# A change to a kernel

A Trainium2 kernel in raw Bass. Each change is traced through the code before it is run; then its result is given, and at the end why.

## The inputs

The reference program's inputs, by name, type and shape:

~~~text
x: float32 [1, 128, 256]
ctx_1024: float32 [1, 12544, 256]
fside_Bx16xSxS2_0: float32 [1, 16, 128, 12544]
mask_BxS2_bf1: bool [1, 12544]
L0_xattn_W_q: float32 [256, 256]
L0_xattn_W_k: float32 [256, 256]
L0_xattn_W_v: float32 [256, 256]
L0_attn_source_embedding: float32 [512, 256]
L0_attn_value_embedding: float32 [512, 256]
L0_attn_Wq: float32 [256, 1024]
L0_attn_bq: float32 [1024]
L0_attn_Wk: float32 [256, 1024]
L0_attn_bk: float32 [1024]
L0_attn_Wv: float32 [256, 1024]
L0_attn_bv: float32 [1024]
L0_attn_Wo: float32 [1024, 256]
L0_attn_bo: float32 [256]
L0_attn_ln_g: float32 [256]
L0_attn_ln_b: float32 [256]
L0_ffn_Wr: float32 [256, 8]
L0_ffn_Wg: float32 [8, 256, 512]
L0_ffn_Wu: float32 [8, 256, 512]
L0_ffn_Wd: float32 [8, 512, 256]
L0_ffn_Sg: float32 [256, 512]
L0_ffn_Su: float32 [256, 512]
L0_ffn_Sd: float32 [512, 256]
L1_xattn_Wq: float32 [256, 256]
L1_xattn_bq: float32 [256]
L1_xattn_Wk: float32 [256, 256]
L1_xattn_bk: float32 [256]
L1_xattn_Wv: float32 [256, 256]
L1_xattn_bv: float32 [256]
L1_xattn_Wo: float32 [256, 256]
L1_xattn_bo: float32 [256]
L1_attn_Win: float32 [256, 256]
L1_attn_bin_: float32 [256]
L1_attn_A_log: float32 [256, 64]
L1_attn_B: float32 [256, 64]
L1_attn_C: float32 [256, 64]
L1_attn_Dp: float32 [256]
L1_attn_dt: float32 [256]
L1_attn_Wout: float32 [256, 256]
L1_attn_bout: float32 [256]
L1_ffn_Wg: float32 [256, 8]
L1_ffn_bg: float32 [8]
L1_ffn_We: float32 [8, 256, 256]
L1_ffn_be: float32 [8, 256]
L2_xattn_Wq: float32 [256, 1024]
L2_xattn_Wk: float32 [256, 1024]
L2_xattn_Wv: float32 [256, 1024]
L2_xattn_Wo: float32 [1024, 256]
L2_attn_Wq: float32 [256, 16, 64]
L2_attn_Wkv_down: float32 [256, 64]
L2_attn_Wk_up: float32 [64, 16, 64]
L2_attn_Wv_up: float32 [64, 16, 64]
L2_attn_Wout: float32 [16, 64, 256]
L2_ffn_router_w: float32 [256, 16]
L2_ffn_router_b: float32 [16]
L2_ffn_w1: float32 [16, 256, 512]
L2_ffn_b1: float32 [16, 512]
L2_ffn_w2: float32 [16, 512, 256]
L2_ffn_b2: float32 [16, 256]
L3_xattn_Wq: float32 [256, 256]
L3_xattn_bq: float32 [256]
L3_xattn_Wk: float32 [256, 256]
L3_xattn_bk: float32 [256]
L3_xattn_Wv: float32 [256, 256]
L3_xattn_bv: float32 [256]
L3_xattn_Wo: float32 [256, 256]
L3_xattn_bo: float32 [256]
L3_attn_Wq: float32 [256, 256]
L3_attn_bq: float32 [256]
L3_attn_Wk: float32 [256, 256]
L3_attn_bk: float32 [256]
L3_attn_Wv: float32 [256, 256]
L3_attn_bv: float32 [256]
L3_attn_Wo: float32 [256, 256]
L3_attn_bo: float32 [256]
L3_ffn_Ws1: float32 [256, 1024]
L3_ffn_bs1: float32 [1024]
L3_ffn_Ws2: float32 [512, 256]
L3_ffn_bs2: float32 [256]
L3_ffn_We1: float32 [12, 256, 1536]
L3_ffn_be1: float32 [12, 1536]
L3_ffn_We2: float32 [12, 768, 256]
L3_ffn_be2: float32 [12, 256]
L3_ffn_Wr: float32 [256, 12]
L3_ffn_br: float32 [12]
~~~

## The kernel

This version passes the check below. Parts that the changes do not touch are left out, as marked.

~~~python
from contextlib import ExitStack, contextmanager
import numpy as np
import concourse.bass as bass
from concourse import mybir
F32 = mybir.dt.float32
BF16 = mybir.dt.bfloat16
U8 = mybir.dt.uint8
I32 = mybir.dt.int32
ALU = mybir.AluOpType
ACT = mybir.ActivationFunctionType
AX = mybir.AxisListType.X
P = 128
# ... lines 13 to 17 left out
GRP = 14
GC = CH // GRP
GW = GC * P
# ... lines 21 to 33 left out
    def sb(self, name, shape, dt=F32):
        return self.ctx.enter_context(self.nc.sbuf_tensor(f"{self.name}_{name}", list(shape), dt))
    def ps(self, name, shape, dt=F32):
# ... lines 37 to 44 left out
        ph = Phase(nc, ctx, name)
# ... lines 46 to 57 left out
def token_norm(nc, ph, com, xnT_ps, busy=18):
    stats, mv, rstd = ph.sb("stats", [P, 6]), ph.sb("mv", [P, 2]), ph.sb("rstd", [P, 1])
    norm_step, root_ready, xn_ready, xnT_in_psum, xnT_ready = (
        ph.sem(s) for s in ("norm_step", "root_ready", "xn_ready", "xnT_in_psum", "xnT_ready"))
# ... lines 62 to 86 left out
TURNS = 4
# ... lines 88 to 92 left out
        self.com, self.at = com, at
# ... lines 94 to 247 left out
class StateKernel:
    PER = 6
    def __init__(self, nc, ph, com, a):
        self.nc, self.com, self.a = nc, com, a
# ... lines 252 to 254 left out
        S = ph.sem
# ... lines 256 to 276 left out
    def scalar_front(self, act):
        act.wait_ge(self.loaded, 64)
        self.nc.scalar.activation(self.a_log[:, :, :], self.a_log[:, :, :], ACT.Exp, bias=0.0,
                                  scale=-1.0).then_inc(self.decay_ready, 1)
# ... lines 281 to 293 left out
    def scalar_step(self, act, g, i):
        act.wait_ge(self.k_step, g * self.n + i + 1)
        self.nc.scalar.activation(self.powers[i][:, :], self.steps[:, :], ACT.Exp, bias=0.0,
                                  scale=self.rate[:, i % KT, bass.ds(g * self.PER + i // KT, 1)]
# ... lines 298 to 326 left out
def prepare_context(nc, com, a, scr, stores):
    with phase(nc, "prep") as ph:
# ... lines 329 to 345 left out
        turn = ph.ps("turn", [P, TURNS, 512])
        work = ph.ps("work", [P, 2, 2, 512])
        norm_vector, norm_scalar, norm_tensor = token_norm(
            nc, ph, com, turn[:, 0, 0:D].rearrange("p (k n) -> p k n", k=KT), busy=0)
        S = ph.sem
# ... lines 351 to 379 left out
        def steps_at(e, g, i):
            if isinstance(g, int) and g < LATE:
                return []
            return [n for n in STEPS_AT[e].get(i, ()) if not isinstance(g, int) or n < LAST_STEPS]
        def done(e, g):
            if isinstance(g, int) and g <= LATE:
                return n_by[e] + g * n_short[e]
            return (g + 1) * n_by[e] - LATE * (n_by[e] - n_short[e])
        def filled(g):
            if isinstance(g, int) and g <= LATE:
# ... lines 390 to 397 left out
        def is_last(g):
            return isinstance(g, int) and g == GRP - 1
# ... lines 400 to 403 left out
        with nc.Block() as block:
# ... lines 405 to 475 left out
            def _(pe):
                norm_tensor(pe)
                def turn_weights(n):
                    for k in range(KT):
                        for o in range(KT):
                            last = nc.tensor.transpose(turn[:, bank_of[n], (k * KT + o) * P:(k * KT + o + 1) * P],
# ... lines 482 to 504 left out
                def turn_group(g):
                    pe.wait_ge(ctx_loaded, g * 16 + 16)
                    for t in range(TURNS):
                        pe.wait_ge(turn_copied["vs"[t % 2]], g * 2 + t // 2 + 1)
                        for j, (c, k) in enumerate(turns[4 * t:4 * t + 4]):
                            last = nc.tensor.transpose(turn[:, t, j * P:(j + 1) * P],
                                                       ctx_nat[:, c, k * P:(k + 1) * P], com.ident[:, :])
                        last.then_inc(turn_in_psum, 1)
                def group(g, plan):
                    for i, (what, j, _e) in enumerate(plan):
# ... lines 515 to 519 left out
                        elif isinstance(g, int) and 0 < g <= LATE:
                            b = len(short) + i - 2
                            e, before = short[b][2], done(short[b][2], g - 1) + rank(b)
                        elif isinstance(g, int) and g == 0:
# ... lines 524 to 530 left out
                        if what in ("s0", "k1", "k3"):
                            if isinstance(g, int) and g == 0 and what == "s0":
# ... lines 533 to 541 left out
                        elif what == "v2":
                            if isinstance(g, int) and g == 0:
# ... lines 544 to 558 left out
            def take_turned(eng, copy, g, ts, plan):
                last_block = plan[-1][1]
                for t in ts:
# ... lines 562 to 564 left out
                    if not (isinstance(g, int) and g == 0):
                        eng.wait_ge(work_full, filled(g) - (0 if last_block // 2 == t else 1))
                    n = 2 if t < 3 else 1
                    copy(ctxT[:, :, 2 * t * P:(2 * t + n) * P].rearrange("p k (c q) -> p c k q", q=P),
                         turn[:, t, 0:n * 2 * P].rearrange("p (c k q) -> p c k q", k=KT, q=P)
# ... lines 570 to 588 left out
            def _(dve):
                norm_vector(dve)
                def take_weights(n_i, n):
                    dve.wait_ge(wT_in_psum, n_i + 1)
                    if n in ("k1", "k3"):
                        for k in range(KT):
                            last = nc.vector.tensor_copy(wT[n][:, k, :].rearrange("p (e h) -> p h e", h=HEADS),
                                                         turn[:, bank_of[n], k * D:(k + 1) * D]
# ... lines 597 to 599 left out
                    nc.vector.tensor_copy(wT[n][:, :, :].rearrange("p k n -> p (k n)"),
                                          turn[:, bank_of[n], :]).then_inc(wT_ready, 1)
# ... lines 602 to 612 left out
                def group(g, plan):
# ... lines 614 to 620 left out
                    for i, (what, j, e) in enumerate(plan):
# ... lines 622 to 632 left out
                        if what == "s0":
                            nc.vector.tensor_reduce(com.mx0[:, bass.ds(g, 1)], w, mybir.AxisListType.XY, ALU.max)
# ... lines 635 to 637 left out
                        if isinstance(g, int) and g == 0 and nk == 0:
# ... lines 639 to 643 left out
                        else:
                            ins = nc.vector.scalar_tensor_tensor(
                                out=out, in0=w, scalar=bk["k3"][:, j:j + 1],
                                in1=mask[:, :].rearrange("p (b s) -> p b s", b=2), op0=ALU.add, op1=ALU.mult)
                        ins.then_inc(freed["v"], 1)
                        nk += 1
                        if isinstance(g, int) and g == LATE - 1 and i == FRONT_AT["v"]:
                            states.vector_front(dve)
                take_turned(dve, nc.vector.tensor_copy, 0, (0, 2), plan)
                each_group(dve, group)
                states.vector_end(dve)
            @block.scalar
            def _(act):
                norm_scalar(act)
                act.wait_ge(qfT_ready, 1)
                def group(g, plan):
                    nk = 0
                    for i, (what, j, e) in enumerate(plan):
                        if i == len(plan) - 1 and not is_last(g):
                            take_turned(act, nc.scalar.copy, g + 1, (1, 3), plan)
                        if e == "s":
                            take_values(act, nc.scalar.copy, g, what, j, i).then_inc(freed["s"], 1)
                            if isinstance(g, int) and g == LATE - 1 and i == FRONT_AT["s"]:
                                states.scalar_front(act)
                            if not isinstance(g, int) and i == 10:
                                act.wait_ge(states.rate_ready, KT)
                                act.wait_ge(states.steps_step, 3)
                            for step in steps_at("s", g, i):
                                states.scalar_step(act, g - LATE, step)
                        elif what in ("k1", "k3"):
                            parts = kparts[nk % 2]
                            act.wait_ge(parts_stored[nk % 2], (g * 2 + nk // 2 + 1) * 16 * N_COPIES)
                            act.wait_ge(freed["v"], done("v", g) + rank(i))
                            nc.scalar.copy(parts[:, 0, :], kf[nk % 2][:, :]).then_inc(hi_ready, 1)
                            act.wait_ge(rest_ready, g * 4 + nk + 1)
                            nc.scalar.copy(parts[:, 1, :], kf[nk % 2][:, :]).then_inc(mid_ready, 1)
                            nk += 1
                take_turned(act, nc.scalar.copy, 0, (1, 3), plan)
                each_group(act, group)
            @block.gpsimd
            def _(pool):
                nc.gpsimd.memset(ones_tile[:, :], 1.0).then_inc(ones_ready, 1)
                nc.gpsimd.memset(vst["v3"][:, :, :, 16:17], 1.0).then_inc(ones_set, 1)
                nc.gpsimd.memset(fill_value[:, :], high_parts(1e8)[2]).then_inc(ones_set, 1)
                for row in (2, 1):
                    pool.wait_ge(ones_set, 4 - row)
                    nc.gpsimd.affine_select(out=fill_value[:, :], in_=fill_value[:, :], compare_op=ALU.is_ge,
                                            fill=high_parts(1e8)[row - 1], base=-row, pattern=[[0, 1]],
                                            channel_multiplier=1).then_inc(ones_set, 1)
                states.on_pool(pool)
                with pool.Fori(0, GRP) as g:
                    for nk in range(4):
                        k, parts = kf[nk % 2], kparts[nk % 2]
                        pool.wait_ge(hi_ready, g * 4 + nk + 1)
                        nc.gpsimd.tensor_tensor(k[:, :], k[:, :], parts[:, 0, :], ALU.subtract).then_inc(rest_ready, 1)
                        pool.wait_ge(mid_ready, g * 4 + nk + 1)
                        nc.gpsimd.tensor_tensor(parts[:, 2, :], k[:, :], parts[:, 1, :],
                                                ALU.subtract).then_inc(parts_ready, 1)
def common(nc, ctx):
    class Shared:
        pass
    com, scr = Shared(), Shared()
    def sb(name, shape, dt=F32):
        return ctx.enter_context(nc.sbuf_tensor("all_" + name, shape, dt))
    com.x, com.xn, com.xnT = sb("x", [P, D]), sb("xn", [P, D]), sb("xnT", [P, KT, P])
    com.ident, com.identb = sb("ident", [P, P]), sb("identb", [P, P], BF16)
    com.root = sb("root", [P, 1])
    com.S, com.mx0 = sb("S", [P, SK]), sb("mx0", [P, GRP])
    com.k_rev = sb("k_rev", [P, KT, P])
    scr.ctxT = nc.dram_tensor("scratch_ctxT", [P, KT, SK], F32).ap()
    scr.fill = nc.dram_tensor("scratch_fill", [1, 6, SK], BF16).ap()
    scr.kstack = {n: nc.dram_tensor("scratch_" + n, [len(p), D, SK], BF16).ap() for n, p in PIECES.items()}
    scr.att1 = nc.dram_tensor("scratch_att1", [HEADS, P, 16], F32).ap()
    scr.v = {n: nc.dram_tensor("scratch_" + n, [HEADS, P, CH, w], F32).ap()
             for n, w in (("v1", 16), ("v2", 64), ("v3", 17))}
    return com, scr
R = 7
LAG = 3
def head_stream(nc, ph, com, heads, vw, att, v_src, q=None, k_half=None, k_loads=None, bias=None, ring=R, lag=LAG,
                by_vector=(1, 3, 5, 8, 10, 12), q_cur=None,
# ... lines 724 to 730 stand in the diff
    bank_of = [b % 3 for b in range(2 * GRP - 1)] + [1]
    user_before = [max(n for n in range(-2 * GRP, b) if bank_of[n] == bank_of[b]) for b in range(2 * GRP)]
    order = [GRP - 2, GRP - 1] + list(range(GRP - 2))
    key_pieces = ((GRP - 2, GRP), (0, GRP // 2), (GRP // 2, GRP - 2))
    last_chunks = ph.sb("last_chunks", [P, 2 * GW]) if heads > 1 else None
    def chunk_at(odd, c):
        if odd and c >= GRP - 2:
            return last_chunks[:, (c - GRP + 2) * GW:(c - GRP + 3) * GW]
        return com.S[:, c * GW:(c + 1) * GW]
    out_ps = ph.ps("out", [P, 512])
    sum_ps = out_ps[:, P:2 * P]
    tiles = P // vw // 2 if vw < 64 else P // vw if vw < P else 1
    if tiles > 1:
        out_parts, select = ph.sb("out_parts", [P, P]), ph.sb("select", [P, vw])
        parts_ready, summed, cleared = ph.sem("parts_ready"), ph.sem("summed"), ph.sem("cleared")
    if bias is not None:
        bias_tile = [ph.sb(f"bias{i}", [P, 2 * GW]) for i in range(GRP // 2)]
        bias_loaded = [ph.sem(f"bias_loaded{i}") for i in range(GRP // 2)]
    S = ph.sem
    scores_full, scores_taken, negmax_ready, max_step = (
        S("scores_full"), S("scores_taken"), S("negmax_ready"), S("max_step"))
    exp_done, turned, weighed, rowsum_taken, out_step, out_taken = (
        S(s) for s in ("exp_done", "turned", "weighed", "rowsum_taken", "out_step", "out_taken"))
    copied = {"v": S("copied_by_vector"), "s": S("copied_by_scalar")}
    k_loaded = [S(f"k_loaded{j}") for j in range(3)]
    v_loaded = [S(f"v_loaded{j}") for j in range(2 if heads > 1 else GRP)]
    held, held_by_vector = S("held"), S("held_by_vector")
    by = ["v" if c in by_vector else "s" for c in range(GRP)]
    n_by = {e: by.count(e) for e in "vs"}
    by_last = by if heads == 1 else ["s" if c % 3 == 2 else "v" for c in range(GRP)]
    def copier(h, c):
        return by_last[c] if isinstance(h, int) and h == heads - 1 else by[c]
    def copies_done(h, c):
        order = by_last if isinstance(h, int) and h == heads - 1 else by
        return (h + 1) * n_by[order[c]] + order[:c + 1].count(order[c])
    more_scores = scores_ps is not None
    class Run:
        pass
    run = Run()
    run.turned_ps, run.turned = turned_ps, turned
    run.exp_done, run.out_taken, run.scores_full, run.negmax = exp_done, out_taken, scores_full, negmax
    run.rowmax, run.negmax_ready, run.max_step = rowmax, negmax_ready, max_step
    def load_keys(sp, h, j, first):
        if k_loads is not None:
            if not first:
                last_used = order.index(key_pieces[j][1] - 1)
                hold(sp, held, scores_full, (h - 1) * 2 * GRP + 2 * last_used + 2)
            for dst, src in k_loads(h, j):
                sp.dma_start(dst, src).then_inc(k_loaded[j], 16)
    def load_bias(sp, h, i, first):
        if bias is not None:
            if not first:
                hold(sp, held, scores_taken, (h - 1) * 2 * GRP + 4 * (i + 1) + 2)
            sp.dma_start(bias_tile[i][:, :], bias(h, i)).then_inc(bias_loaded[i], 16)
    def load_values(sp, h, j, first):
        if not first:
            hold(sp, held, weighed, (h - 1) * GRP + GRP // 2 * (j + 1) + ring)
        if heads == 1:
            for at in range(GRP // 2):
                c = j * (GRP // 2) + at
                before_values(sp, c)
                sp.dma_start(v_half[j][:, at * GC:(at + 1) * GC, :], v_src(h, c)).then_inc(v_loaded[c], 16)
            return
        sp.dma_start(v_half[j][:, :, :], v_src(h, j)).then_inc(v_loaded[j], 16)
    def load_first_head(sp):
        load_keys(sp, 0, 0, True)
        load_bias(sp, 0, 0, True)
        load_keys(sp, 0, 1, True)
        for i in range(1, 4):
            load_bias(sp, 0, i, True)
        load_keys(sp, 0, 2, True)
        for i in range(4, GRP // 2):
            load_bias(sp, 0, i, True)
        load_keys(sp, 1, 0, False)
        load_bias(sp, 1, 0, False)
        load_bias(sp, 1, 1, False)
        load_keys(sp, 1, 1, False)
        load_bias(sp, 1, 2, False)
        load_values(sp, 0, 0, True)
        load_bias(sp, 1, 3, False)
        load_keys(sp, 1, 2, False)
        load_bias(sp, 1, 4, False)
        load_values(sp, 0, 1, True)
        for i in range(5, GRP // 2):
            load_bias(sp, 1, i, False)
    def load_head(sp, k, v, first=False):
        for i in range(GRP // 2):
            if k is not None:
                load_bias(sp, k, i, first)
                if i == 0:
                    load_keys(sp, k, 0, first)
                if i == 3:
                    load_keys(sp, k, 1, first)
                if i == 6:
                    load_keys(sp, k, 2, first)
            if v is not None:
                if i == 3:
                    load_values(sp, v, 0, first)
                if i == 6:
                    load_values(sp, v, 1, first)
    def on_sync(sp):
        sp.sem_inc(scores_taken, 2)
        sp.sem_inc(weighed, ring)
        sp.sem_inc(rowsum_taken, 1)
        sp.sem_inc(out_taken, 1)
        for e in "vs":
            sp.sem_inc(copied[e], n_by[e])
        if heads == 1:
            load_head(sp, 0, 0, True)
        else:
            load_first_head(sp)
            with sp.Fori(0, heads - 2) as h:
                load_head(sp, h + 2, h + 1)
            load_head(sp, None, heads - 1)
    n_k = len(k_loads(0, 0)) if k_loads is not None else 0
    def scores(pe, h, p):
        c = order[p]
        for j, (first_chunk, _) in enumerate(key_pieces):
# ... lines 849 to 855 stand in the diff
                             k_half[j][:, at * HB:(at + 1) * HB], start=True, stop=True).then_inc(scores_full, 1)
    def turn(pe, h, c, odd):
        pe.wait_ge(exp_done, h * GRP + c + 1)
        if c >= 2:
            pe.wait_ge(copied[copier(h, c - 2)], copies_done(h, c - 2))
        elif not (isinstance(h, int) and h == 0):
            pe.wait_ge(copied[copier(h - 1, c - 2 + GRP)], copies_done(h - 1, c - 2 + GRP))
        for i in range(GC):
            last = nc.tensor.transpose(turned_ps[c % 2][:, i * P:(i + 1) * P],
                                       chunk_at(odd, c)[:, i * P:(i + 1) * P], com.ident[:, :])
        last.then_inc(turned, 1)
    def weigh(pe, h, c):
        if heads == 1:
            pe.wait_ge(v_loaded[c], 16)
        elif c % (GRP // 2) == 0:
            pe.wait_ge(v_loaded[c // (GRP // 2)], h * 16 + 16)
        if c == 0:
            pe.wait_ge(out_taken, h + 1)
        pe.wait_ge(copied[copier(h, c)], copies_done(h, c))
        for i in range(GC):
            k = c * GC + i
            v = v_half[k // (CH // 2)][:, k % (CH // 2), :]
            if tiles > 1:
                at = k % tiles * (P // tiles)
                last = nc.tensor.matmul(out_ps[at:at + vw, 0:P], v, pT[c % ring][:, i * P:(i + 1) * P],
                                        start=(k < tiles), stop=(k >= CH - tiles))
                continue
            last = nc.tensor.matmul(out_ps[:, 0:vw], pT[c % ring][:, i * P:(i + 1) * P],
                                    v, start=(k == 0), stop=(k == CH - 1))
        last.then_inc(weighed, 1)
    def sum_tiles(pe, h):
        pe.wait_ge(parts_ready, h + 1)
        nc.tensor.matmul(sum_ps[:, 0:vw], out_parts[:, :], select[:, :], start=True, stop=True).then_inc(summed, 1)
# ... lines 889 to 897 stand in the diff
                sum_tiles(pe, h - 1)
        if beside is not None:
            beside(pe)
        if tiles > 1 and not following:
            sum_tiles(pe, h)
    def on_tensor(pe, before_scores=lambda pe, h: None, beside=None):
        if tiles > 1:
            pe.wait_ge(cleared, 1)
        if more_scores:
            before_scores(pe, 0)
            for c in range(GRP):
                if ctx_loaded is not None and c % 2 == 0:
                    pe.wait_ge(ctx_loaded[c // 2], 16)
                scores(pe, 0, c)
        if heads > 1:
            before_scores(pe, 1)
            tensor_head(pe, 0, 0, True, first=True)
            with pe.Fori(0, heads // 2 - 1) as i:
                for odd in (1, 0):
                    tensor_head(pe, i * 2 + 2 - odd, odd, True)
        tensor_head(pe, heads - 1, (heads - 1) % 2, False, first=heads == 1, beside=beside)
    def copy_turned(eng, copy, h, c):
        eng.wait_ge(turned, h * GRP + c + 1)
        eng.wait_ge(weighed, h * GRP + c + 1)
        copy(pT[c % ring][:, :], turned_ps[c % 2][:, 0:GW]).then_inc(copied[copier(h, c)], 1)
    def take_scores(dve, h, p, odd):
        if bias is not None and p % 2 == 0:
            dve.wait_ge(bias_loaded[p // 2], h * 16 + 16)
        for half, b in enumerate((2 * p, 2 * p + 1)):
            if bias is not None:
                hold(dve, held_by_vector, scores_full, h * 2 * GRP + b + 1)
            else:
                dve.wait_ge(scores_full, h * 2 * GRP + b + 1)
            out, s = chunk_at(odd, order[p])[:, half * HB:(half + 1) * HB], scores_ps[bank_of[b]][:, 0:HB]
            if bias is not None:
                nc.vector.tensor_tensor_reduce(out, s, bias_tile[b // 4][:, b % 4 * HB:(b % 4 + 1) * HB], 1.0, -3.4e38,
                                               ALU.add, ALU.max, rowmax[:, b:b + 1]).then_inc(scores_taken, 1)
# ... lines 935 to 947 stand in the diff
        dve.wait_ge(rowsum_taken, h + 2)
        nc.vector.reciprocal(inverse[:, :], total[:, :]).then_inc(out_step, 1)
        dve.wait_ge(out_step, h + 1)
        dve.wait_ge(weighed, h * GRP + GRP + ring)
        if tiles > 1:
            nc.vector.tensor_copy(out_parts[:, :], out_ps[:, 0:P]).then_inc(parts_ready, 1)
        else:
            divide(dve, h, out_ps)
    def divide(dve, h, product):
        nc.vector.tensor_scalar(att[:, bass.ds(h * vw, vw)], product[:, 0:vw], inverse[:, 0:1], None,
                                ALU.mult).then_inc(out_taken, 1)
    def vector_head(dve, h, odd, following, first=False, beside=None):
        for c in range(GRP):
            if tiles > 1 and c == 3 and not first:
                dve.wait_ge(summed, h)
                divide(dve, h - 1, sum_ps)
                if beside is not None:
                    beside(dve)
            if copier(h, c) == "v":
                copy_turned(dve, nc.vector.tensor_copy, h, c)
# ... lines 968 to 974 stand in the diff
            nc.vector.memset(out_ps[:, 0:P], 0.0)
            nc.vector.reduce_sum(select[:, :], com.ident[:, :].rearrange("p (a e) -> p e a", a=tiles)[:, 0:vw, :],
                                 AX).then_inc(cleared, 1)
# ... lines 978 to 986 stand in the diff
                for odd in (1, 0):
                    vector_head(dve, i * 2 + 2 - odd, odd, True)
        vector_head(dve, heads - 1, (heads - 1) % 2, False, first=heads == 1, beside=beside)
        if tiles > 1:
            dve.wait_ge(summed, heads)
            divide_last(dve, sum_ps, inverse, out_taken)
        dve.wait_ge(out_taken, heads + 1)
    def scalar_head(act, h):
        for c in range(GRP + 2):
            if c < GRP:
                if c == 0:
# ... lines 998 to 1004 stand in the diff
    def on_scalar(act):
        for h in range(heads):
            scalar_head(act, h)
    run.on_sync, run.on_tensor, run.on_vector, run.on_scalar = on_sync, on_tensor, on_vector, on_scalar
    return run
def head_stream_turned(nc, ph, com, att, keys, q, sum_ps):
    ring, lag, VW = 7, 4, 17
    tiles = 4
    MX = STACK["k3"]
    kt, v_half, k_loaded, v_loaded, fill_loaded = keys.kt, keys.v_half, keys.k_loaded, keys.v_loaded, keys.fill_loaded
    pT = [ph.sb(f"pT{i}", [P, GW]) for i in range(ring)]
    rowmax, nm, nm_parts = ph.sb("rowmax", [P, 2 * GRP]), ph.sb("nm", [P, 1]), ph.sb("nm_parts", [P, 3], BF16)
    inverse = ph.sb("inverse", [P, 1])
    out_parts, select = ph.sb("out_parts", [P, P]), ph.sb("select", [P, VW])
    turned_ps = [ph.ps(f"turned{i}", [P, 1024]) for i in range(2)]
    scores_ps = [ph.ps(f"scores{i}", [P, 512]) for i in range(2)] + [sum_ps]
    out_ps = ph.ps("out", [P, 512])
    sum_ps = out_ps[:, P:2 * P]
    nmT_ps = scores_ps[1][:, 0:256].bitcast(BF16)
    S = ph.sem
    scores_full, scores_taken, nm_step, nm_ready, nmT_in_psum, q_ready = (
        S(s) for s in ("scores_full", "scores_taken", "nm_step", "nm_ready", "nmT_in_psum", "max_in_q"))
    turned_full, exp_done, weighed, parts_ready, summed, out_step, out_taken, cleared, held = (
        S(s) for s in ("turned_full", "exp_done", "weighed", "parts_ready", "summed", "out_step", "out_taken",
                       "cleared", "held"))
    N_K = 1
    NB = 2 * GRP
    EARLY = 4
    per_slot = [2] * 12 + [0, 0]
    assert EARLY + sum(per_slot) == NB
    first_bank = [EARLY + sum(per_slot[:c]) for c in range(GRP)]
    class Run:
        pass
    run = Run()
    def on_sync(sp):
        sp.sem_inc(exp_done, 2)
        sp.sem_inc(weighed, ring)
        sp.sem_inc(parts_ready, 1)
        def load_k(h, s, i):
            hold(sp, held, turned_full, (h - 2) * GRP + keys.pieces[i][1] // GW)
            keys.load_k(sp, h, s, i)
        def load_v(h, j):
            hold(sp, held, weighed, (h - 1) * GRP + GRP // 2 * (j + 1) + ring)
            keys.load_v(sp, h, j)
        with sp.Fori(0, HEADS // 2 - 1) as i:
            for s in range(2):
                load_k(i * 2 + s + 2, s, 0)
                load_k(i * 2 + s + 2, s, 1)
                load_v(i * 2 + s + 1, 0)
                load_k(i * 2 + s + 2, s, 2)
                load_v(i * 2 + s + 1, 1)
        for j in range(2):
            load_v(HEADS - 1, j)
    def scores(pe, h, s, b):
        j, at = b // GRP, b % GRP
        for i, (first_key, _) in enumerate(keys.pieces):
            if b * HB == first_key:
                pe.wait_ge(k_loaded[s][i], (h // 2 + 1 if isinstance(h, int) else h[0] + 1) * 16 * N_K)
        hh = h if isinstance(h, int) else h[0] * 2 + h[1]
        if b >= 3:
            pe.wait_ge(scores_taken, hh * NB + b - 2)
        elif not (isinstance(hh, int) and hh == 0):
            if b == 0:
                pe.wait_ge(scores_taken, hh * NB)
            elif b == 1:
                pe.wait_ge(q_ready, hh)
        nc.tensor.matmul(scores_ps[b % 3][:, 0:HB], q[:, bass.ds(hh * P, P)],
                         kt[s][j][:, at * HB:(at + 1) * HB], start=True, stop=True).then_inc(scores_full, 1)
    def turned(pe, h, s, c):
        pe.wait_ge(exp_done, h * GRP + c + 1)
        for i in range(GC):
            k = c % (GRP // 2) * GC + i
            last = nc.tensor.matmul(turned_ps[c % 2][:, i * P:(i + 1) * P],
                                    kt[s][c // (GRP // 2)][:, k * P:(k + 1) * P], q[:, bass.ds(h * P, P)],
                                    start=True, stop=True)
        last.then_inc(turned_full, 1)
    def weigh(pe, h, c):
        if c % (GRP // 2) == 0:
            pe.wait_ge(v_loaded[c // (GRP // 2)], h * 16 + 16)
        if c == 0:
            pe.wait_ge(parts_ready, h + 1)
            if not (isinstance(h, int) and h == 0):
# ... lines 1087 to 1137 left out
    def take_scores(dve, h, b):
        dve.wait_ge(scores_full, h * NB + b + 1)
        nc.vector.reduce_max(rowmax[:, b:b + 1], scores_ps[b % 3][:, 0:HB], AX).then_inc(scores_taken, 1)
    def maxima(dve, h):
        n = 6
        dve.wait_ge(scores_taken, (h + 1) * NB)
        nc.vector.reduce_max(nm[:, :], rowmax[:, :], AX).then_inc(nm_step, 1)
# ... lines 1145 to 1178 left out
    def on_vector(dve):
        nc.vector.memset(out_ps[:, 0:P], 0.0)
        nc.vector.reduce_sum(select[:, :], com.ident[:, :].rearrange("p (a e) -> p e a", a=tiles)[:, 0:VW, :],
                             AX).then_inc(cleared, 1)
# ... lines 1183 to 1195 left out
    def on_scalar(act):
        turn = 4
        with act.Fori(0, HEADS // turn) as g:
            for c in range(turn * GRP):
                act.wait_ge(turned_full, g * turn * GRP + c + 1)
                act.wait_ge(weighed, g * turn * GRP + c + 1)
                nc.scalar.activation(pT[c % ring][:, :], turned_ps[c % 2][:, 0:GW], ACT.Exp).then_inc(exp_done, 1)
# ... lines 1203 to 1248 left out
def cross_attention_16(nc, com, a, scr, layer, begun, load_next, keys=None):
# ... lines 1250 to 1255 left out
    with phase(nc, n + "x") as ph:
# ... lines 1257 to 1281 left out
        else:
            run = head_stream(nc, ph, com, HEADS, 16, att, v_src, q=q_stack, k_half=k_half,
                              k_loads=k_load,
                              bias=lambda h, i: fside[0, bass.ds(h, 1), :, (i - 1) % 7 * 2 * GW:((i - 1) % 7 + 1) * 2 * GW]
# ... lines 1286 to 1296 left out
        with nc.Block() as block:
# ... lines 1298 to 1361 left out
            def _(dve):
# ... lines 1363 to 1388 left out
                else:
                    nc.vector.reduce_sum(place_of[:, :], com.ident[:, :].rearrange("p (a e) -> p e a", e=16),
                                         AX).then_inc(places_ready, 1)
                    nc.vector.reduce_sum(row_of[:, :], com.ident[:, :].rearrange("p (a e) -> p a e", e=16),
                                         AX).then_inc(places_ready, 1)
# ... lines 1394 to 1430 left out
def l2_cross_attention(nc, com, a, scr, ahead, spare, load_next):
# ... lines 1432 to 1441 left out
    with phase(nc, "l2x") as ph:
        S = ph.sem
# ... lines 1444 to 1493 left out
        with nc.Block() as block:
# ... lines 1495 to 1558 left out
            def _(pe):
# ... lines 1560 to 1585 left out
                def weigh(pair, odd, u):
# ... lines 1587 to 1589 left out
                    if u == 0 and not (isinstance(h, int) and h == 0):
# ... lines 1591 to 1618 left out
                def tensor_head(pair, odd, first=False, second=False, last=False):
                    h = pair * 2 + odd
                    if last:
# ... lines 1622 to 1625 left out
                        for u in range(UNITS):
# ... lines 1627 to 1629 left out
                            if u == 5:
                                for e in range(7):
                                    turn = nc.tensor.transpose(scores_ps[0][:, e * P:(e + 1) * P],
                                                               att[:, e * P:(e + 1) * P], com.ident[:, :])
                                turn.then_inc(attT_in_psum, 1)
# ... lines 1635 to 1690 left out
            def _(dve):
# ... lines 1692 to 1699 left out
                def top_of_blocks(h):
                    dve.wait_ge(maxed, (h + 1) * UNITS)
                    nc.vector.reduce_max(top[:, :], tops[:, :].rearrange("p (b t) -> p t b", t=P), AX).then_inc(top_ready, 1)
                def take_largest(h):
                    dve.wait_ge(top_turned, h + 1)
                    nc.vector.reduce_max(largest[:, :], top_ps, AX).then_inc(largest_ready, 1)
# ... lines 1706 to 1718 left out
                def sum_of(h, odd):
                    dve.wait_ge(added, (h + 1) * UNITS)
                    nc.vector.reduce_sum(sum_of_blocks[:, :], sums[odd][:, :].rearrange("p (b t) -> p t b", t=P),
                                         AX).then_inc(blocks_summed, 1)
# ... lines 1723 to 1750 left out
                nc.vector.reduce_sum(select[:, :], com.ident[:, :].rearrange("p (a e) -> p e a", a=2),
                                     AX).then_inc(cleared, 1)
# ... lines 1753 to 1786 left out
                nc.vector.reduce_sum(sum_of_blocks[:, :], sums[1][:, :].rearrange("p (b t) -> p t b", t=P),
                                     AX).then_inc(blocks_summed, 1)
# ... lines 1789 to 1796 left out
            def _(act):
# ... lines 1798 to 1810 left out
                def copy_minus(h):
                    act.wait_ge(minus_full, h + 1)
                    if not (isinstance(h, int) and h == 0):
                        act.wait_ge(shifted, h * UNITS)
                    nc.scalar.copy(minus[:, :], minus_ps).then_inc(minus_ready, 1)
                def exponential(h, u):
                    act.wait_ge(shifted, h * UNITS + u + 1)
                    nc.scalar.activation(in_memory(u), in_memory(u), ACT.Exp).then_inc(exp_done, 1)
# ... lines 1819 to 1855 left out
def gate_steps(nc, ph, com, E, top, eps=0.0, tau=None):
# ... lines 1857 to 1861 left out
    def on_vector(dve, logits_ps, bias=None):
# ... lines 1863 to 1869 left out
        if bias is None:
            then(nc.vector.tensor_copy(lg[:, 0:E], logits_ps))
        else:
            then(nc.vector.tensor_tensor(lg[:, 0:E], logits_ps, bias, ALU.add))
        if tau is not None:
            then(nc.vector.tensor_scalar(lg[:, 0:E], lg[:, 0:E], 1.0 / tau, None, ALU.mult))
        then(nc.vector.reduce_max(big[:, :], lg[:, 0:E], AX))
# ... lines 1877 to 1887 left out
        then(nc.vector.reduce_sum(wsum[:, :], marked[:, 0:E], AX))
# ... lines 1889 to 1893 left out
    def on_scalar(act):
        act.wait_ge(gate_step, 3 if tau is None else 4)
        nc.scalar.activation(prob[:, 0:E], lg[:, 0:E], ACT.Exp, bias=big[:, 0:1], scale=1.0,
# ... lines 1897 to 1899 left out
    def __init__(self, nc, ph, com, at, name, E, router, ups, down, router_bias=None, up_bias=None, down_bias=None, shared=None):
# ... lines 1901 to 1952 left out
def experts(nc, com, a, name, begun, top, hid, act_func, act_at, lin_at=None, U=1, T=4, eps=0.0, tau=None,
# ... lines 1954 to 1960 left out
    with phase(nc, name) as ph:
        S = ph.sem
# ... lines 1963 to 1999 left out
        with nc.Block() as block:
# ... lines 2001 to 2079 left out
            def activate(act, n, r, t_n, bias_at):
# ... lines 2081 to 2088 left out
                else:
                    for t in range(t_n):
                        last = nc.scalar.activation(dst[:, t * P:(t + 1) * P], act_ps[r][:, t * P:(t + 1) * P], act_func,
                                                    bias=bias_at(t), scale=1.0)
# ... lines 2093 to 2192 left out
        S = ph.sem
# ... lines 2194 to 2269 left out
class FewKeys:
    def __init__(self, nc, ph, com, keys, width, qm, kT, v, mask):
        self.nc, self.ph, self.com, self.keys, self.width = nc, ph, com, keys, width
# ... lines 2273 to 2277 left out
        S = ph.sem
# ... lines 2279 to 2287 left out
        (self.scores_full, self.masked, self.max_step, self.exp_done, self.inverse_ready, self.probs_ready, self.turned,
         self.pT_ready, self.out_full, self.att_ready, self.att_turned, self.attT_ready) = (S(s) for s in (
             "scores_full", "masked", "max_step", "exp_done", "inverse_ready", "probs_ready", "turned", "pT_ready",
             "out_full", "att_ready", "att_turned", "attT_ready"))
    def on_tensor(self, pe):
# ... lines 2293 to 2301 left out
        def turn(r):
            pe.wait_ge(self.probs_ready, r + 1)
            if r >= 2:
                pe.wait_ge(self.pT_ready, r - 1)
            for b in range(4):
                last = nc.tensor.transpose(self.t_ps[r % 2][:, b * P:(b + 1) * P], self.e[r][:, b * P:(b + 1) * P],
                                           self.com.ident[:, :])
            last.then_inc(self.turned, 1)
# ... lines 2310 to 2328 left out
        for r in range(self.rounds):
            turn(r)
# ... lines 2331 to 2340 left out
    def on_vector(self, dve):
        nc, per, keys = self.nc, self.per, self.keys
        steps = 0
        def maximum(r):
# ... lines 2345 to 2351 left out
            nc.vector.reduce_max(self.big[:, cols], self.e[r][:, :].rearrange("p (h s) -> p h s", h=per),
                                 AX).then_inc(self.max_step, 1)
            dve.wait_ge(self.max_step, 2 * r + 1)
            nc.vector.tensor_scalar(self.big[:, cols], self.big[:, cols], -1.0, None, ALU.mult).then_inc(self.max_step, 1)
# ... lines 2356 to 2378 left out
    def on_scalar(self, act):
        nc, per, keys = self.nc, self.per, self.keys
        def exponents(r):
            act.wait_ge(self.max_step, 2 * r + 2)
            for j in range(per):
                h = r * per + j
                last = nc.scalar.activation(self.e[r][:, j * keys:(j + 1) * keys], self.e[r][:, j * keys:(j + 1) * keys],
                                            ACT.Exp, bias=self.big[:, h:h + 1], scale=1.0,
# ... lines 2387 to 2410 left out
        S = ph.sem
# ... lines 2412 to 2487 left out
def l2_attention(nc, com, a, begun, load_next):
    W, LD = 64, a["L2_attn_Wkv_down"].shape[1]
    AW = HEADS * W
    NT = AW // P
    with phase(nc, "l2a") as ph:
        S = ph.sem
# ... lines 2494 to 2583 left out
def l1_state_space(nc, com, a, weights, ahead, load_next):
    RING = 4
    with phase(nc, "l1a") as ph:
        S = ph.sem
# ... lines 2588 to 2605 left out
        with nc.Block() as block:
# ... lines 2607 to 2666 left out
            def _(dve):
# ... lines 2668 to 2676 left out
                for l in range(P):
                    for t in range(KT):
                        if l >= RING:
                            dve.wait_ge(conv_done, (l - RING) * KT + t + 1)
                        nc.vector.tensor_tensor_reduce(out=products[:, l % RING, t, 0:l + 1],
                                                       in0=com.k_rev[:, t, P - 1 - l:P], in1=uT[:, t, 0:l + 1],
                                                       op0=ALU.mult, op1=ALU.add, scale=1.0, scalar=0.0,
# ... lines 2684 to 2692 left out
def l0_attention(nc, com, a, begun, load_next):
    W = 64
    VW = W + 1
    AW = HEADS * W
    NT, ST = AW // P, a["L0_attn_source_embedding"].shape[0] // P
    TILES = ST + 1
    Q = ST
    with phase(nc, "l0a") as ph:
        S = ph.sem
# ... lines 2702 to 2705 left out
        bias, bvT = {"k": begun.bk, "q": ph.sb("bq", [P, AW])}, ph.sb("bvT", [P, NT])
# ... lines 2707 to 2740 left out
        with nc.Block() as block:
            @block.sync
            def _(sp):
                for m in "qv":
                    sp.dma_start(w[m][:, :, :], a["L0_attn_W" + m].rearrange("(k p) n -> p k n", p=P)).then_inc(w_loaded[m], 16)
                    if m == "q":
                        sp.dma_start(bias[m][:, :], a["L0_attn_bq"].partition_broadcast(P)).then_inc(w_loaded[m], 16)
# ... lines 2748 to 2841 left out
            def _(act):
# ... lines 2843 to 2851 left out
                def exponential(i):
                    act.wait_ge(low_ready, i + 1)
                    nc.scalar.activation(low[i % 2][:, :], low[i % 2][:, :], ACT.Exp).then_inc(exp_low, 1)
                def square(i):
                    act.wait_ge(feature_ready, i + 1)
                    nc.scalar.activation(low[i % 2][:, :], feature[:, i, :], ACT.Square,
                                         bias=minus_one[:, 0:1]).then_inc(square_ready, 1)
# ... lines 2859 to 2881 left out
                for r in range(NT):
# ... lines 2883 to 2885 left out
                    nc.scalar.activation(probs[r % 4], scores_ps[r % 2][:, :], ACT.Exp).then_inc(exp_done, 1)
# ... lines 2887 to 2889 left out
            def _(dve):
                def shift(i):
                    m = "q" if i == Q else "k"
                    dve.wait_ge(w_loaded[m], 32)
                    for half in range(2):
                        c = slice(half * 512, (half + 1) * 512)
                        dve.wait_ge(product_full, 2 * i + half + 1)
                        nc.vector.tensor_tensor(feature[:, i, c], product_ps[i % 2][half][:, :], bias[m][:, c],
# ... lines 2898 to 2909 left out
                def sum_squares(i):
                    dve.wait_ge(square_ready, i + 1)
                    nc.vector.reduce_sum(inverse[:, i, :], low[i % 2][:, :].rearrange("p (h e) -> p h e", e=W),
                                         AX).then_inc(squares_summed, 1)
# ... lines 2914 to 2989 left out
        com, scr = common(nc, ctx)
# ... lines 2991 to 3055 left out
    for i, (shape, dtype) in enumerate(_OUTS):
# ... lines 3057 to 3061 left out
~~~

## The check

Each version is built for the chip and then run in the instruction-level simulator with its race detector on. The run must end, and the outputs must be finite and agree with the reference within bounds. A version can fail by a data race, a semaphore race, a deadlock, NaN or inf, wrong values, a read of memory that it has not written, or a refusal by the build. The simulator fills memory that was never written with NaN and refuses most reads of bytes that still belong to an earlier tile.

## Change 1, to the kernel above

~~~diff
--- before.py
+++ after.py
@@ -724,7 +724,7 @@
                 ctxT=None, ctx_loaded=None, sum_ps=None, before_values=None):
     v_half = [ph.sb(f"v_half{j}", [P, CH // 2, vw]) for j in range(2)]
     pT = [ph.sb(f"pT{i}", [P, GW]) for i in range(ring)]
-    rowmax, negmax = ph.sb("rowmax", [P, 2 * GRP]), ph.sb("negmax", [P, 1])
+    rowmax, negmax = ph.sb("rowmax", [P, 2 * GRP]), ph.sb("negmax", [P, 2])
     rowsum, total, inverse = ph.sb("rowsum", [P, GRP]), ph.sb("total", [P, 1]), ph.sb("inverse", [P, 1])
     turned_ps = [ph.ps(f"turned{i}", [P, 1024]) for i in range(2)]
     scores_ps = [ph.ps(f"scores{i}", [P, 512]) for i in range(2)] + [sum_ps] if q is not None else None
@@ -849,7 +849,7 @@
             if c == first_chunk:
                 pe.wait_ge(k_loaded[j], (h + 1) * 16 * n_k)
         for half, b in enumerate((2 * p, 2 * p + 1)):
-            if not (isinstance(h, int) and user_before[b] < 0):
+            if not (isinstance(h, int) and h == 0 and user_before[b] < 0):
                 pe.wait_ge(scores_taken, h * 2 * GRP + user_before[b] + 1 + 2)
             j, at = (2 * c + half) // GRP, (2 * c + half) % GRP
             nc.tensor.matmul(scores_ps[bank_of[b]][:, 0:HB], q[:, bass.ds(h * P, P)],
@@ -889,9 +889,9 @@
     def tensor_head(pe, h, odd, following, first=False, beside=None):
         for c in range(GRP + lag):
             if c < GRP:
-                turn(pe, h, c, odd)
                 if following:
                     scores(pe, h + 1, c)
+                turn(pe, h, c, odd)
             if c >= lag:
                 weigh(pe, h, c - lag)
             if tiles > 1 and c == 1 and not first:
@@ -935,13 +935,13 @@
             else:
                 nc.vector.tensor_scalar(out, s, 1.0, -3.4e38, ALU.mult, ALU.max,
                                         accum_out=rowmax[:, b:b + 1]).then_inc(scores_taken, 1)
-    def max_of(dve, h, rowmax_ap=None):
+    def max_of(dve, h, odd, rowmax_ap=None):
         if rowmax_ap is None:
             dve.wait_ge(scores_taken, (h + 1) * 2 * GRP + 2)
             rowmax_ap = rowmax[:, :]
-        nc.vector.reduce_max(negmax[:, :], rowmax_ap, AX).then_inc(max_step, 1)
+        nc.vector.reduce_max(negmax[:, odd:odd + 1], rowmax_ap, AX).then_inc(max_step, 1)
         dve.wait_ge(max_step, h + 1)
-        nc.vector.tensor_scalar(negmax[:, :], negmax[:, :], -1.0, None, ALU.mult).then_inc(negmax_ready, 1)
+        nc.vector.tensor_scalar(negmax[:, odd:odd + 1], negmax[:, odd:odd + 1], -1.0, None, ALU.mult).then_inc(negmax_ready, 1)
     def leave(dve, h):
         dve.wait_ge(exp_done, h * GRP + GRP)
         nc.vector.reduce_sum(total[:, :], rowsum[:, :], AX).then_inc(rowsum_taken, 1)
@@ -968,7 +968,7 @@
             if following:
                 take_scores(dve, h + 1, c, 1 - odd)
         if following:
-            max_of(dve, h + 1)
+            max_of(dve, h + 1, 1 - odd)
         leave(dve, h)
     def on_vector(dve, beside=None, divide_last=None):
         if tiles > 1:
@@ -978,9 +978,9 @@
         if more_scores:
             for c in range(GRP):
                 take_scores(dve, 0, c, 0)
-            max_of(dve, 0)
+            max_of(dve, 0, 0)
         else:
-            max_of(dve, 0, com.mx0[:, :])
+            max_of(dve, 0, 0, com.mx0[:, :])
         if heads > 1:
             vector_head(dve, 0, 0, True, first=True)
             with dve.Fori(0, heads // 2 - 1) as i:
@@ -998,7 +998,7 @@
                     act.wait_ge(negmax_ready, h + 1)
                     act.wait_ge(rowsum_taken, h + 1)
                 s = chunk_at(h % 2, c)
-                nc.scalar.activation(s, s, ACT.Exp, bias=negmax[:, 0:1], scale=1.0,
+                nc.scalar.activation(s, s, ACT.Exp, bias=negmax[:, h % 2:h % 2 + 1], scale=1.0,
                                      accum_out=rowsum[:, c:c + 1]).then_inc(exp_done, 1)
             if c >= 2 and copier(h, c - 2) == "s":
                 copy_turned(act, nc.scalar.copy, h, c - 2)
~~~

### Trace

1. The diff, in order.
   - Hunk 1: SBUF `negmax` grows from [P, 1] to [P, 2], 4 bytes per partition.
   - Hunk 2: `scores` skips its `scores_taken` wait only for int h == 0 with a negative `user_before[b]`.
   - Hunk 3: `tensor_head` issues `scores(h + 1, c)` before `turn(h, c)`. This touches the three score banks, `com.S`, `last_chunks` and `scores_full`.
   - Hunk 4: `max_of` takes `odd` and writes column `negmax[:, odd:odd + 1]`.
   - Hunks 5 and 6: the callers pass `1 - odd`, or 0 for head 0.
   - Hunk 7: the exponential takes its bias from `negmax[:, h % 2:h % 2 + 1]`.

2. Hunk 2, by numbers. With GRP = 14, `bank_of` is b % 3 for b = 0..26, and 1 for b = 27. Negative n index it from the end: -1 is bank 1, -2 bank 2, -3 bank 1, -4 bank 0. So `user_before[0..2]` = -4, -1, -2, then b - 3 up to b = 26, and 25 for b = 27. SP first adds 2 to `scores_taken`. For h = 1 the new waits are 28 - 4 + 3 = 27, then 30, then 29. These mean 25, 28 and 27 takes of head 0, that is, b = 24, 27 and 26 taken. Those are exactly the former users of the banks.

3. Is hunk 2 needed, and is it sufficient? Formerly `turn(0, 0)` stood before `scores(1, 0)`. It waits `exp_done` >= 1, which follows `negmax_ready` and so all 28 takes. That cover has gone, and the explicit waits replace it. For loop heads h is an expression, so the wait was always emitted. A bank with a take still outstanding is never overwritten.

4. Can a take of head h+1 overwrite a chunk of `com.S` that head h still needs? `order` is 12, 13, 0, ..., 11. Position p = 2 writes chunk 0; `scores(h+1, 2)` is now issued after `turn(h, 1)`. Position 7 writes chunk 5 after `turn(h, 6)`; position 13 writes chunk 11 after `turn(h, 12)`. The Trainium skill's page "TensorE: Matmul & The Clock Gate" states that MATMULs start and complete in program order, and describes a transpose as a MATMUL with transpose mode on. So the `scores_full` increment of position p covers the transposes of chunks up to p - 1, one more than chunk p - 2. Each transpose had waited for its `exp_done`, so ScalarE's access is covered too.

5. Positions 0 and 1 write chunks 12 and 13, whose buffer goes by parity in `chunk_at(odd, c)`. Head h+1 uses the buffer that head h-1 used. `turn(h-1, 13)` lies in the preceding `tensor_head`, ahead of `scores(h+1, 0)`. Head h reads the other buffer. In the first trip, head 1 goes to `last_chunks`, while head 0 has `com.S`. No shared byte remains.

6. `negmax`: the last `scores(h+1, 13)` now follows only `turn(h, 12)`. Thus `max_of(h+1)` may run while `exp(h, 13)` still reads its bias. With one column this would be a race. The new write goes to `1 - odd`. Head 0: `vector_head(dve, 0, 0, ...)` writes column 1, head 1's column. In the loop, odd = 1 gives h = 2i + 1 and writes column 0 for head 2i + 2; odd = 0 gives h = 2i + 2 and writes column 1 for head 2i + 3. `on_scalar` is a Python loop over heads, so `h % 2` is an int and matches.

7. When is a column reused? `max_of(h+2)` writes the column of head h. Between them VectorE runs `leave(dve, h)`, with `dve.wait_ge(exp_done, h * GRP + GRP)`. All 14 exponentials of head h are therefore complete. The reader in head h+2 waits `negmax_ready` >= h + 3, and the negation waits `max_step` >= h + 3 after the reduction, so neither reads an older value.

8. Which bytes are first read? Head 0 reads column 0, written by `max_of(dve, 0, 0)` or by the `mx0` form. With heads == 1 only column 0 is used. Both operands stay [P, 1] fp32 in SBUF, at an offset of 0 or 4 bytes, element aligned and legal for both engines.

9. Could the new PE order close a cycle with VectorE? `scores(h+1, c)` for b = 2c + 1 (c from 1 to 12) waits for take 2c - 2, in position c - 1. VectorE reaches it after `copy_turned(h, c-1)` where that copy is its own, which needs `turn(h, c-1)`, issued one iteration earlier.
   - c = 1: b = 3 needs take 0; VectorE needs only `turn(h, 0)` and the end of `leave(h-1)`.
   - c = 7: b = 15 needs take 12 of position 6; `turn(h, 6)` has been issued.
   - c = 13: b = 27 needs take 25 of position 12; `turn(h, 12)` has been issued.
   - c = 0: the waits need only takes of head h, all ahead of `leave(h-1)` on VectorE.

10. The other waits on that path. `leave(h-1)` needs `weighed` for the whole of head h-1, issued before `tensor_head(h)`. At c = 1 `sum_tiles(h-1)` waits `parts_ready`, from that same `leave`. At c = 3 VectorE waits `summed` >= h, issued at PE c = 1, and PE's `weigh(h, 0)` waits the divide. That divide needs position 2 taken, and `scores(h+1, 2)` is already issued. With the default ring = 7, `copy_turned(h, c)` needs `weigh` of c - 7, issued at iteration c - 4 with lag 3. No cycle with the default ring and lag.

11. ScalarE: `exp(h, 0)` waits `rowsum_taken` >= h + 1 and `negmax_ready` >= h + 1, both from VectorE before `vector_head(h)`. Its copy of chunk c - 2 waits `turned`. A `turn(h, c)` delayed by one scores pair still comes, because step 9 shows that the pair's waits are met.

12. SP: the score keys and bias for head h+2 hold on `scores_full` and `scores_taken` of head h+1, produced during `tensor_head(h)`. For example, `load_keys(h+2, 0)` needs (h+1)·28 + 4, while its first consumer is now at the head of `tensor_head(h+1)`. `load_values(h+1, 0)` in the same queue needs `weigh(h, 6)`, at iteration 9 of head h with the default lag. None of the loads in front of it needs `turn(h+1, 0)`. In the first head, the loads for head 1 hold only on head 0's scores, all issued before `tensor_head(0)`. The queue moves on.

13. `rowmax`: the reduction in `max_of(h+1)` is followed by `dve.wait_ge(max_step, h + 2)` before any take of head h+2 on the same engine. `rowsum` is still summed after all `exp_done` and rewritten after `rowsum_taken`. Neither depended on the old PE order.

14. `run.negmax` and `run.scores_full` are exported, and any consumers of them, like any body passed as `before_scores`, would be in left-out lines. A consumer using the whole `negmax`, or relying on the last `scores_full` to cover `turn(h, 13)`, cannot be examined; the verdict does not rest on it.

15. Weighing: no failing line was found. The riskiest new access is the write of the next head's maximum while `exp(h, 13)` may run. It is closed by the parity column, and its reuse by `exp_done` in `leave`. The early scores of head 1 are closed by the `h == 0` condition. The forecast is a pass, with any unseen consumers as the remaining doubt.

Verdict before the run: it passes the check (chance of passing: 88 in 100).

### Result

The version passed the check.

## Why change 1 passed

A near version failed with a data race:

~~~text
PsumBankConflict: PSUM bank conflict (core 0): DVE READ(l1x_scores1) and the earlier PE WRITE(l1x_scores1) both use PSUM bank 6, partitions 0-31, and nothing orders them: the earlier instruction is PE instruction #1999 and engine DVE is only synchronized with PE instructions through #1997.
Prior Instruction I-3830 :  PE Matmult out=[dt.float32@l1x_scores1_set:[[512, 128], [1, 448]]] in=[dt.bfloat16@l1x_k_half1_set+4928:[[6272, 128], [1, 448]], dt.bfloat16@l1x_q_stack_set+128:[[2048, 128], [1, 128]]] start_tensor_calc=True stop_tensor_calc=True tile_size=(128, 128) tile_position=(0, 0)  update:S[l1x_scores_full]++1
[cut]
~~~

From that version to this one:

~~~diff
--- before.py
+++ after.py
@@ -850,5 +850,5 @@
                 pe.wait_ge(k_loaded[j], (h + 1) * 16 * n_k)
         for half, b in enumerate((2 * p, 2 * p + 1)):
-            if not (isinstance(h, int) and user_before[b] < 0):
+            if not (isinstance(h, int) and h == 0 and user_before[b] < 0):
                 pe.wait_ge(scores_taken, h * 2 * GRP + user_before[b] + 1 + 2)
             j, at = (2 * c + half) // GRP, (2 * c + half) % GRP
~~~

The easiest place to break is the start of head 1's scores. `scores(pe, h + 1, c)` now stands before `turn(pe, h, c, odd)`, so nothing from `exp_done` precedes the first two score matmuls of head 1. The line that holds is `if not (isinstance(h, int) and h == 0 and user_before[b] < 0):`. For h = 1 it emits `scores_taken` waits of 27, 30 and 29 for b = 0, 1, 2. SP adds 2 at the start, so they mean 25, 28 and 27 takes, which cover the banks' former users b = 24, 27 and 26.

The near version lacked `h == 0` and skipped these waits. Its message names a PE write of `l1x_scores1` with `l1x_q_stack_set+128` (head 1) and `l1x_k_half1_set+4928`, which is 11 × 448. That is chunk 12, half 1, so b = 1. The DVE read is likely the take of head 0's b = 27, the last user of that bank.

The kernel before the change skipped the same waits. There `turn(0, 0)` came first and waited `exp_done`, which follows `negmax_ready` and all 28 takes. The deciding rule comes from the message: two engines on one PSUM bank and partitions must be ordered. The PSUM page agrees. The parity column of `negmax` protects the bias still read by the last exponential.

The trace in hindsight. The forecast was right. Steps 2 and 3 decided it: they computed the waits 27, 30 and 29 and saw that the cover from `turn(0, 0)` had gone. The near run confirms that loss at b = 1. Steps 6 and 7 close the `negmax` reuse, and steps 9 to 12 the possible cycles with the default ring and lag. Step 14 left open any consumers of `run.negmax` and `run.scores_full` in left-out lines; the pass settles for the simulator that none causes a failure there, and settles nothing about a chip.

To carry over. When an issue is moved ahead of a wait that covered it indirectly, recheck each condition that skips its own wait for first uses, and confirm that it skips only where the bank has no earlier user or where a remaining wait still covers that user.
